# A change to a kernel

A Trainium2 kernel in raw Bass. Each change is traced through the code before it is run; then its result is given, and at the end why.

## The kernel

This version passes the check below. Parts that the changes do not touch are left out, as marked.

~~~python
from contextlib import ExitStack
import concourse.bass as bass
from concourse import mybir
F32 = mybir.dt.float32
BF16 = mybir.dt.bfloat16
I32 = mybir.dt.int32
U32 = mybir.dt.uint32
ALU = mybir.AluOpType
ACT = mybir.ActivationFunctionType
AX = mybir.AxisListType
FEAT = (1, 2, 0)
def build(nc, r_user, r_item, r_his, table_user, table_i1, table_i2, table_i3, w_att1, b_att1,
          w_att2, b_att2, w1, b1, a1, g1, be1, w2, b2, a2, g2, be2, w3, b3, out):
    B, HIST, NF = r_his.shape
    V, D = table_i1.shape
    VU, DU = table_user.shape
    HID = w_att1.shape[0]
    H1, H2 = w1.shape[0], w2.shape[0]
    tables = (table_i1, table_i2, table_i3)
    E = NF * D
    EPS = 1e-8
    ROUND = 1.5 * 2.0 ** 23
    POS = HIST // 2
    POSP = 112
    HI, LO = 40, 25
    MID = LO // 2
    FAR = 2.0 ** 100
    HB = 8
    LP = LO + 1
    HJ, U, W = HB + NF * HI, NF * LP, NF * LO
    TILE, HALF = 128, 64
    TILES = B // TILE
    STEPS = 16
    SLOTS = 32
    PER = 16
    RING = 6
    MH = H1 // 2
    ROUNDS = ((0, 4), (4, 8), (8, 12), (12, 16), (16, 19), (19, 22), (22, 25))
    NR = len(ROUNDS)
    assert HI * LO == V and HJ <= 128 and STEPS * 8 == TILE and 2 * POS == HIST
    with ExitStack() as ctx:
        def sb(name, shape, dt=F32):
            return ctx.enter_context(nc.sbuf_tensor(name, shape, dt))
        def pb(name, shape, dt=F32):
            return ctx.enter_context(nc.psum_tensor(name, shape, dt))
        def sem(name):
            return ctx.enter_context(nc.semaphore(name))
        scoretab_flat = sb("scoretab", [128, 2 * NF * HALF * 3 * LO], BF16)
        scoretab = scoretab_flat[:, :].rearrange("p (h j b k v) -> p h j b k v", h=2, j=NF, b=HALF, k=3)
        scores_flat = sb("scores_b", [HJ, TILE * 3 * LO], BF16)
        scores_b = scores_flat[:, :].rearrange("p (b k v) -> p b k v", k=3, v=LO)
        wsum_ring = sb("wsum_ring", [128, 2, W, TILE // 4])
        weightsum = sb("weightsum", [128, 4, LO, TILE // 4])
        onehot_hi = sb("onehot_hi", [POSP, RING, PER, HJ], BF16)
        onehot_lo = sb("onehot_lo", [POS, 2, PER, NF, LP], BF16)
        scaled_lo = sb("scaled_lo", [POS, 2, PER, 3, U], BF16)
# ... lines 57 to 61 left out
        parts = sb("parts", [POS, 2, PER, 3, 2], BF16)
# ... lines 63 to 78 left out
        table_blk = sb("table_blk", [HJ, LO, NF, D])
# ... lines 80 to 94 left out
        vcol = sb("vcol", [E, 2])
        browseT = sb("browseT", [E, TILE])
        userT = sb("userT", [DU, TILE])
        weights_flat = weightsum[:, :, :, :].rearrange("p w l b -> p (w l b)")
        w1_rows = weights_flat[0:MH, 0:2 * (2 * E + DU)].rearrange("p (m k) -> p m k", m=2)
        wa = weights_flat[0:HID, 2048:2048 + 4 * E].rearrange("p (a j e) -> p a j e", a=4, j=NF)
        wd = weights_flat[0:HID + 1, 2560:2560 + E + 1]
        w2col = weights_flat[0:HID + 1, 2688:2688 + E + 1]
        w1T = sb("w1T", [E, 3, 2, MH])
# ... lines 104 to 110 left out
        x1_rows = nc.dram_tensor("x1_rows", [MH, 2, B], F32).ap()
# ... lines 112 to 116 left out
        tail1 = scoretab_flat[0:MH, :].bitcast(F32)
        gate1 = tail1[:, 0:2 * B].rearrange("p (m b) -> p m b", m=2)
        norm1 = tail1[:, 2 * B:4 * B].rearrange("p (m b) -> p m b", m=2)
        tail2 = wsum_ring[0:H2, :, :, :].rearrange("p a u b -> p (a u b)")
        x2, gate2 = tail2[:, 0:B], tail2[:, B:2 * B]
        norm2 = weightsum[0:H2, :, :, :].rearrange("p a l b -> p (a l b)")[:, 0:B]
        sel = pb("sel", [128, 4, 512])
        wsum_ps = pb("wsum_ps", [128, 2, 512])
        acc = pb("acc", [128, 512])
        misc = pb("misc", [128, 512])
# ... lines 127 to 159 left out
        scaled_ready = sem("scaled_ready")
        wsum_full = sem("wsum_full")
        wsum_copied = sem("wsum_copied")
        scoretab_zero = sem("scoretab_zero")
        scoretab_clear = sem("scoretab_clear")
        scoretab_in = [sem(f"scoretab_in{c}") for c in range(5)]
        weightsum_in = sem("weightsum_in")
        split_full = sem("split_full")
        split_copied = sem("split_copied")
        task_full = sem("task_full")
        task_copied = sem("task_copied")
# ... lines 171 to 181 left out
        out_done = sem("out_done")
        def hi_first(j):
            return HB + j * HI
        def ring_slot(n):
            return n % 5 if n < STEPS - 1 else RING - 1
        def sums_before(k, n):
            return 2 * k - (8 if 5 <= n < STEPS - 1 else 10 if n < 5 else 2 * STEPS - 2)
        def ring_used(k, n):
            return not isinstance(k, int) or sums_before(k, n) > 0
        prologue = (["attw"] + [("tableT", i) for i in range(7)] + [("digit", 1, 0), ("digit", 0, 0), "item", "query",
                                                                    "w1T", "w1uT", "w2T"])
        DIGITS0 = prologue.index(("digit", 0, 0)) + 1
        ITEM0 = prologue.index("item") + 1
        QUERY0 = prologue.index("query") + 1
        def bank(seq):
            b = sel[:, seq % 4, :] if isinstance(seq, int) and seq < len(prologue) else misc[:, :]
            return b, b.bitcast(BF16)
        def split_bank(first, r):
            banks = [acc[:, :], misc[:, :], wsum_ps[:, 0, :]] + [sel[:, i, :] for i in range(4)]
            n = ROUNDS[r][1] - ROUNDS[r][0]
            return (banks[r] if first else acc[:, :])[:, 0:n * TILE].rearrange("p (b l) -> p b l", l=n)
        FIN = ["finish", "layer1"]
        PARTS = 7
        FIN_SLOT = 9
        EVERY = {0: "item", 1: "query", 2: ("digit", 1, 1), 3: ("digit", 0, 1), FIN_SLOT + PARTS - 1: "finish",
                 FIN_SLOT + PARTS: "layer1", 19: "userT", 20: ("digit", 1, 0), 21: ("digit", 0, 0)}
        IN_FIRST = {s: w for s, w in EVERY.items() if w not in FIN}
        IN_LAST = {s: w for s, w in EVERY.items() if w not in ("item", "query", ("digit", 1, 0), ("digit", 0, 0))}
        def tasks_of(t):
            if isinstance(t, int) and t == 0:
                return IN_FIRST
            return IN_LAST if isinstance(t, int) and t == TILES - 1 else EVERY
        def tasks_start(t):
            if isinstance(t, int) and t == 0:
                return len(prologue)
            return (t - 1) * len(EVERY) + (len(prologue) + len(IN_FIRST))
        def task_before(t, slot):
            return tasks_start(t) + sorted(tasks_of(t)).index(slot)
        LAST_FIN = tasks_start(TILES - 1) + len(IN_LAST)
        ROWS = (0, 16, 32, 64, 96, 128)
        CHUNKS = len(ROWS) - 1
        split_at = {}
        for r, (l0, l1) in enumerate(ROUNDS):
            for piece in ("all", 1, 2):
                split_at[7 + len(split_at)] = (r, piece)
        SPLIT_DONE = 3 * NR
        LAG = 5
        AHEAD = 2
        N_SMALL = 2 * NF + 1 + 3 + 8
        EARLY = 3
        RUN = 7
# ... lines 233 to 236 left out
        def _(sp):
            def await_ge(signal, value):
                sp.wait_ge(signal, value)
                if not isinstance(value, int):
                    sp.sem_inc(sp_passed, 1)
# ... lines 242 to 261 left out
            def load_rows(h):
                await_ge(digits_b_ready, 2 * h)
                sp.dma_start(raw[:, :], his_rows[bass.ds(h * 2 * HALF, 2 * HALF), :]).then_inc(raw_in, 16)
            def turn_hi(t, n):
                k = t * STEPS + n
                await_ge(hi_ready, k + 1)
                await_ge(lo_rows_ready, k + 1)
                if not (isinstance(k, int) and k < 4):
                    await_ge(sel_full, 2 * k - 6)
                sp.dma_start(hiT[:, n % 4, 0:PER * POSP].rearrange("p (g l) -> p g l", g=PER),
                             onehot_hi[:, ring_slot(n), :, :].rearrange("p g h -> p (g h)"), transpose=True
                             ).then_inc(hiT_in[n % 4], 16)
            def place_scores(t, c):
                await_ge(split_copied, SPLIT_DONE * (t + 1))
                b0, b1 = ROWS[c], ROWS[c + 1]
                if isinstance(t, int) and t == 0:
                    sp.wait_ge(scoretab_zero, b0 // HALF + 1)
                else:
                    await_ge(sel_full, SLOTS * t - (SLOTS - b1 // 4))
                hb, rows = b0 // HALF, slice(b0 % HALF, b0 % HALF + b1 - b0)
                for j in range(NF):
                    r = slice(hi_first(j), hi_first(j) + HI)
                    sp.dma_start(scoretab[r, hb, j, rows, :, :].rearrange("p b k v -> p (b k v)"),
                                 scores_b[r, b0:b1, :, :].rearrange("p b k v -> p (b k v)")
                                 ).then_inc(scoretab_in[c], 16)
            def keep_x1(t):
                await_ge(task_copied, task_before(t + 1, FIN_SLOT + PARTS) + 1)
                sp.dma_start(x1_rows[:, :, bass.ds(t * TILE, TILE)], x1_tile[:, :, :]).then_inc(x1_out, 16)
            def tile(t, last=False):
                for n in range(STEPS):
                    if n == 14 and not last:
                        place_scores(t + 1, 0)
                    if n + AHEAD < STEPS:
                        turn_hi(t, n + AHEAD)
                    elif not last:
                        turn_hi(t + 1, n + AHEAD - STEPS)
                    if n < 2:
                        place_scores(t, 3 + n)
                    if n in (2, 9) and not last:
                        load_rows(2 * t + 2 + n // 9)
                    if n == 11 and not last and not (isinstance(t, int) and t == 0):
                        keep_x1(t - 1)
                    if n == 11 and last:
                        sp.wait_ge(x1_out, 16 * (TILES - 2))
                        sp.wait_ge(scoretab_in[CHUNKS - 1], TILES * NF * 16)
                        sp.dma_start(x1[:, :, 0:(TILES - 2) * TILE], x1_rows[:, :, 0:(TILES - 2) * TILE]).then_inc(x1_in, 16)
                    if n >= 14 and not last:
                        place_scores(t + 1, n - 13)
# ... lines 310 to 322 left out
        def _(pool):
            n_step = [0]
            def await_ge(signal, value):
                pool.wait_ge(signal, value)
                if not isinstance(value, int):
                    pool.sem_inc(pool_passed, 1)
            def chain(ins):
                n_step[0] += 1
                ins.then_inc(pool_step, 1)
                pool.wait_ge(pool_step, n_step[0])
            def copy_item_ids(t, made):
                pool.tensor_copy(ids_now[:, 0:NF], ids_u[:, bass.ds(t, 1), 0:NF].rearrange("p o f -> p (o f)")
                                 ).then_inc(ids_ready, 1)
                await_ge(ids_ready, made)
            def gather_items(features):
                for j in features:
                    pool.indirect_dma_start(out=item_rows[:, j, :], out_offset=None, in_=tables[FEAT[j]],
                                            in_offset=bass.IndirectOffsetOnAxis(ap=ids_now[:, j:j + 1], axis=0)
                                            ).then_inc(item_rows_in, 16)
            def gather_users(t, made):
                pool.tensor_copy(ids_now[:, NF:NF + 1], ids_u[:, bass.ds(t, 1), NF:NF + 1].rearrange("p o f -> p (o f)")
                                 ).then_inc(ids_ready, 1)
                await_ge(ids_ready, made)
                pool.indirect_dma_start(out=user_rows[:, :], out_offset=None, in_=table_user,
                                        in_offset=bass.IndirectOffsetOnAxis(ap=ids_now[:, NF:NF + 1], axis=0)
                                        ).then_inc(user_rows_in, 16)
# ... lines 349 to 351 left out
                def twice(ap):
                    return ap.unsqueeze(2).to_broadcast([POS, PER, 2])
# ... lines 354 to 370 left out
            def step(t, n, last=False):
                split(t, n)
                if n == 1 and not last:
                    await_ge(task_full, task_before(t, 0) + 1)
                    copy_item_ids(t + 2, 2 * t + 3)
                    gather_items((0,))
                if n == 2 and not last:
                    gather_items((1, 2))
                if n == 3:
                    if not (isinstance(t, int) and t == 0):
                        await_ge(task_full, tasks_start(t) - 2)
                    gather_users(t, 2 * t + (3 if last else 4))
            chain(pool.memset(identf[:, :], 0.0))
            chain(pool.affine_select(out=identf[:, :], in_=identf[:, :], compare_op=ALU.not_equal, fill=1.0,
# ... lines 385 to 421 left out
        def _(pe):
            def await_ge(signal, value):
                pe.wait_ge(signal, value)
                if not isinstance(value, int):
                    pe.sem_inc(pe_passed, 1)
            def hi_columns(s4, g):
                return onehot_hi[0:POS, s4, g, :]
            def read_scores(t, s):
                k = t * SLOTS + s
                if s % 2 == 0:
                    pe.wait_ge(hiT_in[s // 2 % 4], 16 * (t * (STEPS // 4) + s // 8 + 1))
                if 4 * s in ROWS:
                    pe.wait_ge(scoretab_in[ROWS.index(4 * s)], (t + 1) * (NF * 16))
                if not (isinstance(k, int) and k < 2):
                    pe.wait_ge(score_ready, k - 1)
                for c in range(8):
                    b = (s % 16) * 4 + c // 2
                    o = sel[:, 2 * (s % 2) + c // 4, (c % 4) * W:(c % 4 + 1) * W].rearrange("p (j v) -> p j v", j=NF)
                    g = (s % 2) * 8 + c
                    rows = hiT[0:HJ, s // 2 % 4, g * POSP:g * POSP + 128]
                    for i in range(3):
                        mm = pe.matmul(o, rows, scoretab[0:HJ, s // 16, :, b, i, :],
                                       start=(i == 0), stop=(i == 2))
                mm.then_inc(sel_full, 1)
            def add_scores(t, s):
                k = t * SLOTS + s
                n = s // 2
                pe.wait_ge(scaled_ready, t * STEPS + n + 1)
                if not (isinstance(k, int) and k < 2):
                    pe.wait_ge(wsum_copied, k - 1)
                for b in range(4):
                    for i in range(6):
                        g = (s % 2) * 8 + 2 * b + i // 3
                        mm = pe.matmul(wsum_ps[:, s % 2, b * W:(b + 1) * W].rearrange("p (j v) -> p j v", j=NF),
                                       hi_columns(ring_slot(n), g),
                                       scaled_lo[:, n % 2, g, i % 3, :].rearrange("p (j v) -> p j v", j=NF)[:, :, 0:LO],
                                       start=(i == 0), stop=(i == 5))
                mm.then_inc(wsum_full, 1)
# ... lines 460 to 475 left out
            def task(what, seq, t, part=0, parts_n=1):
                def share(items):
                    return items[part * len(items) // parts_n:(part + 1) * len(items) // parts_n]
# ... lines 479 to 514 left out
                elif name == "digit":
                    hb, kind = what[2], what[1]
                    await_ge(digits_b_ready, (t * 2 + hb) * 2 + 2 - kind)
                    src = digits_b[:, kind, :].rearrange("p (l f) -> p f l", f=NF)
                    for j in range(NF):
# ... lines 520 to 525 left out
                    if isinstance(t, int) and t == 0:
                        await_ge(mapq_ready, 1)
                    mm = pe.matmul(misc[0:E + 1, 0:TILE], mapq[:, :], item_now[:, :], start=True, stop=True)
                elif name == "finish":
                    if part == 0:
                        await_ge(weightsum_in, (t + 1) * (4 * NF * 16))
                    for lo in share(range(LO)):
                        mm = pe.matmul(misc[0:E, 0:TILE].rearrange("p (w b) -> p w b", w=4),
                                       table_blk[:, lo, :, :].rearrange("p j e -> p (j e)"),
                                       weightsum[0:HJ, :, lo, :], start=(lo == 0), stop=(lo == LO - 1))
                elif name == "userT":
                    await_ge(user_rows_in, (t + 1) * 16)
                    mm = pe.transpose(misc[0:DU, 0:TILE], user_rows[:, :], identf[:, :])
                elif name == "layer1":
                    items = item_prev[:, :]
                    if isinstance(t, int) and t >= TILES - 2:
                        items = item_last[:, :] if t == TILES - 2 else item_now[0:E, :]
                    for m in range(2):
                        o = misc[0:MH, m * TILE:(m + 1) * TILE]
                        pe.matmul(o, w1T[:, 0, m, :], items, start=True, stop=False)
                        pe.matmul(o, w1T[:, 1, m, :], browseT[:, :], start=False, stop=False)
                        mm = pe.matmul(o, w1T[0:DU, 2, m, :], userT[:, :], start=False, stop=True)
                if part == parts_n - 1:
                    mm.then_inc(task_full, 1)
            def slot(t, s, last=False):
                read_scores(t, s)
                here = tasks_of(t)
                if FIN_SLOT <= s < FIN_SLOT + PARTS:
                    end = FIN_SLOT + PARTS - 1
                    if end in here:
                        task("finish", task_before(t, end), t - 1, s - FIN_SLOT, PARTS)
                elif s in here:
                    what = here[s]
                    of = t
                    if what in ("item", "query", ("digit", 1, 0), ("digit", 0, 0)):
                        of = t + 1
                    elif what == "layer1":
                        of = t - 1
                    task(what, task_before(t, s), of)
                if s >= LAG:
                    add_scores(t, s - LAG)
                elif not (isinstance(t, int) and t == 0):
                    add_scores(t - 1, s - LAG + SLOTS)
                if s in split_at and not last:
                    r, piece = split_at[s]
                    if r == 0 and piece == "first":
                        await_ge(task_copied, task_before(t, 1) + 1)
                    split_piece(r, piece, SPLIT_DONE * (t + 1) + (3 * r + (piece if piece in (1, 2) else 0)))
            pe.wait_ge(const_ready, 1)
# ... lines 575 to 610 left out
        def _(act):
# ... lines 612 to 629 left out
                act.dma_start(par2[:, i:i + 1], v.rearrange("(p o) -> p o", o=1)).then_inc(small_in, 16)
                n_small += 1
            assert n_small == N_SMALL
            def copy_sums(t, s):
                act.wait_ge(wsum_full, t * SLOTS + s + 1)
                k = t * 4 + s // 8
                if s % 8 == 0 and not (isinstance(k, int) and k < 2):
                    act.wait_ge(weightsum_in, NF * 16 * (k - 1))
                act.activation(wsum_ring[:, (s // 8) % 2, :, 4 * (s % 8):4 * (s % 8) + 4]
                               .rearrange("p u b -> p b u"),
                               wsum_ps[:, s % 2, 0:4 * W].rearrange("p (b u) -> p b u", b=4), ACT.Copy
                               ).then_inc(wsum_copied, 1)
            def split_copy(r, stage, full, first=False):
                act.wait_ge(split_full, full)
                act.activation(scores_b[:, :, stage, slice(*ROUNDS[r])], split_bank(first, r), ACT.Copy
                               ).then_inc(split_copied, 1)
            def task(what, seq, t):
                misc, misc_b = bank(seq)
                act.wait_ge(task_full, seq + 1)
                name = what if isinstance(what, str) else what[0]
                if name == "attw":
                    act.activation(vcol[:, :], misc[0:E, 0:2], ACT.Copy).then_inc(vcol_ready, 1)
                    act.activation(mapq[0:E, E:E + 1], misc[0:E, 0:1], ACT.Copy)
                    ins = act.activation(mapq[E:E + 1, :], misc[E:E + 1, 2:E + 3], ACT.Copy)
                elif name == "tableT":
                    i = what[1]
                    w = min(4, LO - 4 * i)
                    ins = act.activation(tableT[0:E, 4 * i:4 * i + w, :].rearrange("p l h -> p (l h)"),
                                         misc[0:E, 0:w * HJ], ACT.Copy)
                elif name == "w1T":
                    ins = act.activation(w1T[:, 0:2, :, :].rearrange("p g m h -> p (g m h)"), misc[0:E, 0:4 * MH], ACT.Copy)
                elif name == "w1uT":
                    ins = act.activation(w1T[0:DU, 2, :, :].rearrange("p m h -> p (m h)"), misc[0:DU, 0:2 * MH], ACT.Copy)
                elif name == "w2T":
                    ins = act.activation(w2T[:, :, :].rearrange("p m h -> p (m h)"), misc[0:MH, 0:2 * H2], ACT.Copy)
                elif name == "digit":
                    kind, hb = what[1], what[2]
                    if not (isinstance(t, int) and t == 0):
                        if kind == 1:
                            act.wait_ge(hi_ready, (t - 1) * STEPS + 8 * hb + 8)
                        else:
                            act.wait_ge(lo_ready, (t - 1) * STEPS + 8 * hb + 8)
                    src = misc_b[0:POS, 0:2 * NF * HALF]
                    ins = act.activation(digits[:, hb, kind, :, :, :].rearrange("p g j d -> p j g d"),
                                         src.rearrange("p (j g) -> p j g", j=NF).unsqueeze(3)
                                         .to_broadcast([POS, NF, 2 * HALF, 2]), ACT.Copy)
                elif name == "item":
                    if not (isinstance(t, int) and t <= 1):
                        act.activation(item_prev[:, :], item_last[:, :], ACT.Copy).then_inc(item_kept, 1)
                        act.wait_ge(item_kept, 2 * t - 2)
                    if not (isinstance(t, int) and t == 0):
                        act.activation(item_last[:, :], item_now[0:E, :], ACT.Copy).then_inc(item_kept, 1)
                        act.wait_ge(item_kept, 2 * t - 1)
                    ins = act.activation(item_now[0:E, :], misc[0:E, 0:TILE], ACT.Copy)
                elif name == "query":
                    ins = act.activation(queryT[:, :], misc[0:E + 1, 0:TILE], ACT.Copy)
                elif name == "finish":
                    ins = act.activation(browseT[:, :], misc[0:E, 0:TILE], ACT.Copy)
                elif name == "userT":
                    ins = act.activation(userT[:, :], misc[0:DU, 0:TILE], ACT.Copy)
                elif name == "layer1":
                    direct = isinstance(t, int) and t >= TILES - 2
                    if direct:
                        act.wait_ge(scoretab_in[CHUNKS - 1], TILES * NF * 16)
                    for m in range(2):
                        o = x1[:, m, t * TILE:(t + 1) * TILE] if direct else x1_tile[:, m, :]
                        ins = act.activation(o, misc[0:MH, m * TILE:(m + 1) * TILE], ACT.Identity, bias=par1[:, 0, m:m + 1])
                ins.then_inc(task_copied, 1)
            def collect_sums(t, w, j):
                k = 4 * t + w
                if j == 0:
                    act.wait_ge(wsum_copied, 8 * k + 8)
                    if not (isinstance(k, int) and k < 1):
                        act.wait_ge(weightsum_in, NF * 16 * k)
                    if w == 0 and not (isinstance(t, int) and t == 0):
                        act.wait_ge(task_full, task_before(t, FIN_SLOT + PARTS - 1) + 1)
                r = slice(hi_first(j) if j else 0, hi_first(j) + HI)
                act.dma_start(weightsum[r, w, :, :].rearrange("p l b -> p (l b)"),
                              wsum_ring[r, w % 2, j * LO:(j + 1) * LO, :].rearrange("p l b -> p (l b)")
                              ).then_inc(weightsum_in, 16)
            def scale_raw(h):
                act.wait_ge(raw_in, 16 * (h + 1))
                act.activation(raw_f[:, :], raw[:, :], ACT.Identity, bias=offset[:, :], scale=1.0 / LO
                               ).then_inc(raw_f_ready, 1)
            def lo_rows(t, n):
                k = t * STEPS + n
                hb, g0 = n // 8, (n % 8) * PER
                if n in (0, 8):
                    if isinstance(t, int) and t == 0 and n == 0:
                        act.wait_ge(task_copied, DIGITS0)
                    elif n == 0:
                        act.wait_ge(task_copied, tasks_start(t))
                    else:
                        act.wait_ge(task_copied, task_before(t, 3) + 1)
                if ring_used(k, n):
                    act.wait_ge(wsum_full, sums_before(k, n))
                low = digits[:, hb, 0, g0:g0 + PER, :, 0]
                rows = onehot_hi[0:POS, ring_slot(n), :, 1:1 + 2 * NF].rearrange("p g (j i) -> p g j i", i=2)
                act.activation(rows[:, :, :, 0], low, ACT.Identity, bias=centre[:, :])
                act.activation(rows[:, :, :, 1], low, ACT.Square, bias=centre[:, :]).then_inc(lo_rows_ready, 1)
            def slot(t, s, last=False):
                here = tasks_of(t)
                if s in here:
                    what = here[s]
                    of = t
                    if what in ("item", "query", ("digit", 1, 0), ("digit", 0, 0)):
                        of = t + 1
                    elif what in FIN:
                        of = t - 1
                    task(what, task_before(t, s), of)
                if s >= LAG:
                    copy_sums(t, s - LAG)
                elif not (isinstance(t, int) and t == 0):
                    copy_sums(t - 1, s - LAG + SLOTS)
                ahead = s // 2 + AHEAD
                if s % 2 == 0 and ahead < STEPS:
                    lo_rows(t, ahead)
                elif s % 2 == 0 and not last:
                    lo_rows(t + 1, ahead - STEPS)
                if s in (4, 5, 6) and not (isinstance(t, int) and t == 0):
                    collect_sums(t - 1, 3, s - 4)
                for w, first in enumerate((16, 20, 28)):
                    if first <= s < first + NF:
                        collect_sums(t, w, s - first)
                if s in (8, 23) and not last:
                    scale_raw(2 * t + 2 + s // 23)
                if s == SLOTS - 2 and not last and not (isinstance(t, int) and t == 0):
                    act.wait_ge(x1_out, 16 * t)
                if s in split_at and split_at[s][1] != "first" and not last:
                    r, piece = split_at[s]
                    stage = piece if piece in (1, 2) else 0
                    if r == 0 and stage == 0:
                        for c in range(CHUNKS):
                            act.wait_ge(scoretab_in[c], (t + 1) * (NF * 16))
                    split_copy(r, stage, SPLIT_DONE * (t + 1) + (3 * r + stage + 1))
# ... lines 765 to 783 left out
            for s in range(SLOTS):
                slot(TILES - 1, s, last=True)
            for s in range(SLOTS - LAG, SLOTS):
                copy_sums(TILES - 1, s)
            for j in range(NF):
                collect_sums(TILES - 1, 3, j)
            for i, what in enumerate(FIN):
                task(what, LAST_FIN + i, TILES - 1)
            act.wait_ge(dve_tail, 1)
# ... lines 793 to 808 left out
            for q in range(4):
                c = slice(q * 512, (q + 1) * 512)
                act.activation(gate2[:, c], x2[:, c], ACT.Sigmoid, bias=dice[0:H2, 2, 4:5], scale=dice[0:H2, 2, 3:4])
                act.activation(norm2[:, c], x2[:, c], ACT.Identity, bias=dice[0:H2, 2, 4:5],
                               scale=dice[0:H2, 2, 3:4]).then_inc(gate_ready, 1)
            for q in range(4):
                act.wait_ge(head_full, 4 + q + 1)
# ... lines 816 to 818 left out
        def _(dve):
            def onehot_high(t, n):
                k = t * STEPS + n
                hb, g0 = n // 8, (n % 8) * PER
                if n == 0:
                    dve.wait_ge(task_copied, DIGITS0 - 1 if isinstance(t, int) and t == 0 else tasks_start(t) - 1)
                elif n == 8:
                    dve.wait_ge(task_copied, task_before(t, 2) + 1)
                if ring_used(k, n):
                    dve.wait_ge(wsum_full, sums_before(k, n))
                dve.tensor_tensor(onehot_hi[0:POS, ring_slot(n), :, HB:].rearrange("p g (j v d) -> p g j v d", j=NF, d=2),
                                  digits[:, hb, 1, g0:g0 + PER, :, :].unsqueeze(3)
                                  .to_broadcast([POS, PER, NF, HI // 2, 2]),
                                  iota_hi[:, :].rearrange("p (v d) -> p v d", d=2).unsqueeze(1).unsqueeze(1)
                                  .to_broadcast([POS, PER, NF, HI // 2, 2]),
                                  ALU.is_equal).then_inc(hi_ready, 1)
            def onehot_low(t, n):
                k = t * STEPS + n
                hb, g0 = n // 8, (n % 8) * PER
                if n == 0:
                    dve.wait_ge(task_copied, DIGITS0 if isinstance(t, int) and t == 0 else tasks_start(t))
                elif n == 8:
                    dve.wait_ge(task_copied, task_before(t, 3) + 1)
                if not (isinstance(k, int) and k < 2):
                    dve.wait_ge(scaled_ready, k - 1)
                dve.tensor_tensor(onehot_lo[:, n % 2, :, :, :].rearrange("p q j (v d) -> p (q j) v d", d=2),
                                  digits[:, hb, 0, g0:g0 + PER, :, :].rearrange("p g j d -> p (g j) d").unsqueeze(2)
                                  .to_broadcast([POS, PER * NF, LP // 2, 2]),
                                  iota_lo[:, :].rearrange("p (v d) -> p v d", d=2).unsqueeze(1)
                                  .to_broadcast([POS, PER * NF, LP // 2, 2]),
                                  ALU.is_equal).then_inc(lo_ready, 1)
            def pick(t, s):
                k = t * SLOTS + s
                n = s // 2
                g0 = (s % 2) * 8
                dve.wait_ge(sel_full, k + 1)
                dve.tensor_reduce(score_j[:, n % 2, g0:g0 + 8, :].rearrange("p (q c) j -> p q (c j)", q=2),
                                  sel[0:POS, 2 * (s % 2):2 * (s % 2) + 2, 0:4 * W].rearrange("p q (c v) -> p q c v", v=LO),
                                  AX.X, ALU.max).then_inc(score_ready, 1)
# ... lines 858 to 958 left out
            def chain(ins):
                tail_n[0] += 1
                ins.then_inc(dve_tail_pre, 1)
                dve.wait_ge(dve_tail_pre, tail_n[0])
            def moments(x, rows, m0, m1, q0):
                for m in range(m0, m1):
                    for q in range(q0, 4):
                        ins = dve.bn_stats(stats[0:rows, m, q, :], x(m)[:, q * 512:(q + 1) * 512])
                chain(ins)
                for m in range(m0, m1):
                    ins = dve.bn_aggr(mv[0:rows, m, :], stats[0:rows, m, :, :].rearrange("p q s -> p (q s)"))
                chain(ins)
                dve.tensor_scalar(dice[0:rows, m0:m1, 0], mv[0:rows, m0:m1, 1], float(B) / (B - 1), EPS,
                                  ALU.mult, ALU.add).then_inc(dve_tail, 1)
            def affine(rows, m0, m1, gamma, beta, alpha):
                d = dice[0:rows, m0:m1, :]
                dve.tensor_scalar(d[:, :, 5], alpha, -1.0, 1.0, ALU.mult, ALU.add)
                chain(dve.reciprocal(d[:, :, 2], d[:, :, 1]))
                chain(dve.tensor_tensor(d[:, :, 3], d[:, :, 2], gamma, ALU.mult))
                chain(dve.tensor_tensor(d[:, :, 6], mv[0:rows, m0:m1, 0], d[:, :, 3], ALU.mult))
                dve.tensor_tensor(d[:, :, 4], beta, d[:, :, 6], ALU.subtract).then_inc(dve_tail, 1)
# ... lines 980 to 999 left out
_INS = ['r_user', 'r_item', 'r_rec_his', 'L0_rec_table_user', 'L0_rec_table_i1', 'L0_rec_table_i2',
# ... lines 1001 to 1003 left out
def kernel(**inputs):
# ... lines 1005 to 1009 left out
    for name in _INS:
        a = np.ascontiguousarray(inputs[name])
        arrays[f"in_{name}_dram"] = a
        args.append(nc.dram_tensor(f"in_{name}_dram", a.shape, mybir.dt.from_np(a.dtype), kind="ExternalInput").ap())
    rows = inputs["r_user"].shape[0]
    out = nc.dram_tensor("out_0_dram", (rows,), F32, kind="ExternalOutput").ap()
# ... lines 1016 to 1019 left out
~~~

## The check

Each version is built for the chip and then run in the instruction-level simulator with its race detector on. The run must end, and the outputs must be finite and agree with the reference within bounds. A version can fail by a data race, a semaphore race, a deadlock, NaN or inf, wrong values, a read of memory that it has not written, or a refusal by the build. The simulator fills memory that was never written with NaN and refuses most reads of bytes that still belong to an earlier tile.

## Change 1, to the kernel above

~~~diff
--- before.py
+++ after.py
@@ -33,7 +33,7 @@
     STEPS = 16
     SLOTS = 32
     PER = 16
-    RING = 6
+    RING = 8
     MH = H1 // 2
     ROUNDS = ((0, 4), (4, 8), (8, 12), (12, 16), (16, 19), (19, 22), (22, 25))
     NR = len(ROUNDS)
@@ -49,8 +49,7 @@
         scoretab = scoretab_flat[:, :].rearrange("p (h j b k v) -> p h j b k v", h=2, j=NF, b=HALF, k=3)
         scores_flat = sb("scores_b", [HJ, TILE * 3 * LO], BF16)
         scores_b = scores_flat[:, :].rearrange("p (b k v) -> p b k v", k=3, v=LO)
-        wsum_ring = sb("wsum_ring", [128, 2, W, TILE // 4])
-        weightsum = sb("weightsum", [128, 4, LO, TILE // 4])
+        weightsum = sb("weightsum", [128, LO, TILE])
         onehot_hi = sb("onehot_hi", [POSP, RING, PER, HJ], BF16)
         onehot_lo = sb("onehot_lo", [POS, 2, PER, NF, LP], BF16)
         scaled_lo = sb("scaled_lo", [POS, 2, PER, 3, U], BF16)
@@ -95,7 +94,7 @@
         vcol = sb("vcol", [E, 2])
         browseT = sb("browseT", [E, TILE])
         userT = sb("userT", [DU, TILE])
-        weights_flat = weightsum[:, :, :, :].rearrange("p w l b -> p (w l b)")
+        weights_flat = weightsum[:, :, :].rearrange("p l b -> p (l b)")
         w1_rows = weights_flat[0:MH, 0:2 * (2 * E + DU)].rearrange("p (m k) -> p m k", m=2)
         wa = weights_flat[0:HID, 2048:2048 + 4 * E].rearrange("p (a j e) -> p a j e", a=4, j=NF)
         wd = weights_flat[0:HID + 1, 2560:2560 + E + 1]
@@ -117,9 +116,9 @@
         tail1 = scoretab_flat[0:MH, :].bitcast(F32)
         gate1 = tail1[:, 0:2 * B].rearrange("p (m b) -> p m b", m=2)
         norm1 = tail1[:, 2 * B:4 * B].rearrange("p (m b) -> p m b", m=2)
-        tail2 = wsum_ring[0:H2, :, :, :].rearrange("p a u b -> p (a u b)")
+        tail2 = onehot_hi[0:H2, :, :, :].rearrange("p r g h -> p (r g h)").bitcast(F32)
         x2, gate2 = tail2[:, 0:B], tail2[:, B:2 * B]
-        norm2 = weightsum[0:H2, :, :, :].rearrange("p a l b -> p (a l b)")[:, 0:B]
+        norm2 = weightsum[0:H2, :, :].rearrange("p l b -> p (l b)")[:, 0:B]
         sel = pb("sel", [128, 4, 512])
         wsum_ps = pb("wsum_ps", [128, 2, 512])
         acc = pb("acc", [128, 512])
@@ -163,7 +162,6 @@
         scoretab_zero = sem("scoretab_zero")
         scoretab_clear = sem("scoretab_clear")
         scoretab_in = [sem(f"scoretab_in{c}") for c in range(5)]
-        weightsum_in = sem("weightsum_in")
         split_full = sem("split_full")
         split_copied = sem("split_copied")
         task_full = sem("task_full")
@@ -183,11 +181,11 @@
         def hi_first(j):
             return HB + j * HI
         def ring_slot(n):
-            return n % 5 if n < STEPS - 1 else RING - 1
-        def sums_before(k, n):
-            return 2 * k - (8 if 5 <= n < STEPS - 1 else 10 if n < 5 else 2 * STEPS - 2)
-        def ring_used(k, n):
-            return not isinstance(k, int) or sums_before(k, n) > 0
+            return n % RING
+        def sums_before(k):
+            return 2 * (k - RING + 1)
+        def ring_used(k):
+            return not isinstance(k, int) or k >= RING
         prologue = (["attw"] + [("tableT", i) for i in range(7)] + [("digit", 1, 0), ("digit", 0, 0), "item", "query",
                                                                     "w1T", "w1uT", "w2T"])
         DIGITS0 = prologue.index(("digit", 0, 0)) + 1
@@ -200,11 +198,12 @@
             banks = [acc[:, :], misc[:, :], wsum_ps[:, 0, :]] + [sel[:, i, :] for i in range(4)]
             n = ROUNDS[r][1] - ROUNDS[r][0]
             return (banks[r] if first else acc[:, :])[:, 0:n * TILE].rearrange("p (b l) -> p b l", l=n)
-        FIN = ["finish", "layer1"]
-        PARTS = 7
-        FIN_SLOT = 9
-        EVERY = {0: "item", 1: "query", 2: ("digit", 1, 1), 3: ("digit", 0, 1), FIN_SLOT + PARTS - 1: "finish",
-                 FIN_SLOT + PARTS: "layer1", 19: "userT", 20: ("digit", 1, 0), 21: ("digit", 0, 0)}
+        FIN = ["finish_b", "layer1"]
+        SPANS = {"finish_b": (6, 9), "layer1": (15, 3), "finish_a": (27, 5)}
+        LAST = {what: first + parts - 1 for what, (first, parts) in SPANS.items()}
+        EVERY = {0: "item", 1: "query", 2: ("digit", 1, 1), 3: ("digit", 0, 1), LAST["finish_b"]: "finish_b",
+                 LAST["layer1"]: "layer1", 19: "userT", 20: ("digit", 1, 0), 21: ("digit", 0, 0),
+                 LAST["finish_a"]: "finish_a"}
         IN_FIRST = {s: w for s, w in EVERY.items() if w not in FIN}
         IN_LAST = {s: w for s, w in EVERY.items() if w not in ("item", "query", ("digit", 1, 0), ("digit", 0, 0))}
         def tasks_of(t):
@@ -217,6 +216,12 @@
             return (t - 1) * len(EVERY) + (len(prologue) + len(IN_FIRST))
         def task_before(t, slot):
             return tasks_start(t) + sorted(tasks_of(t)).index(slot)
+        def digits_copied(t, kind, hb):
+            if hb:
+                return task_before(t, 3 - kind) + 1
+            if isinstance(t, int) and t == 0:
+                return DIGITS0 - kind
+            return task_before(t - 1, 21 - kind) + 1
         LAST_FIN = tasks_start(TILES - 1) + len(IN_LAST)
         ROWS = (0, 16, 32, 64, 96, 128)
         CHUNKS = len(ROWS) - 1
@@ -226,7 +231,7 @@
                 split_at[7 + len(split_at)] = (r, piece)
         SPLIT_DONE = 3 * NR
         LAG = 5
-        AHEAD = 2
+        AHEAD = 3
         N_SMALL = 2 * NF + 1 + 3 + 8
         EARLY = 3
         RUN = 7
@@ -285,7 +290,7 @@
                                  scores_b[r, b0:b1, :, :].rearrange("p b k v -> p (b k v)")
                                  ).then_inc(scoretab_in[c], 16)
             def keep_x1(t):
-                await_ge(task_copied, task_before(t + 1, FIN_SLOT + PARTS) + 1)
+                await_ge(task_copied, task_before(t + 1, LAST["layer1"]) + 1)
                 sp.dma_start(x1_rows[:, :, bass.ds(t * TILE, TILE)], x1_tile[:, :, :]).then_inc(x1_out, 16)
             def tile(t, last=False):
                 for n in range(STEPS):
@@ -378,7 +383,7 @@
                     gather_items((1, 2))
                 if n == 3:
                     if not (isinstance(t, int) and t == 0):
-                        await_ge(task_full, tasks_start(t) - 2)
+                        await_ge(task_full, task_before(t - 1, 19) + 1)
                     gather_users(t, 2 * t + (3 if last else 4))
             chain(pool.memset(identf[:, :], 0.0))
             chain(pool.affine_select(out=identf[:, :], in_=identf[:, :], compare_op=ALU.not_equal, fill=1.0,
@@ -526,13 +531,14 @@
                     if isinstance(t, int) and t == 0:
                         await_ge(mapq_ready, 1)
                     mm = pe.matmul(misc[0:E + 1, 0:TILE], mapq[:, :], item_now[:, :], start=True, stop=True)
-                elif name == "finish":
+                elif name in ("finish_a", "finish_b"):
+                    half = 0 if name == "finish_a" else 1
                     if part == 0:
-                        await_ge(weightsum_in, (t + 1) * (4 * NF * 16))
+                        await_ge(wsum_copied, t * SLOTS + (half + 1) * (SLOTS // 2))
                     for lo in share(range(LO)):
-                        mm = pe.matmul(misc[0:E, 0:TILE].rearrange("p (w b) -> p w b", w=4),
-                                       table_blk[:, lo, :, :].rearrange("p j e -> p (j e)"),
-                                       weightsum[0:HJ, :, lo, :], start=(lo == 0), stop=(lo == LO - 1))
+                        mm = pe.matmul(misc[0:E, 0:HALF], table_blk[:, lo, :, :].rearrange("p j e -> p (j e)"),
+                                       weightsum[0:HJ, lo, half * HALF:(half + 1) * HALF],
+                                       start=(lo == 0), stop=(lo == LO - 1))
                 elif name == "userT":
                     await_ge(user_rows_in, (t + 1) * 16)
                     mm = pe.transpose(misc[0:DU, 0:TILE], user_rows[:, :], identf[:, :])
@@ -540,27 +546,30 @@
                     items = item_prev[:, :]
                     if isinstance(t, int) and t >= TILES - 2:
                         items = item_last[:, :] if t == TILES - 2 else item_now[0:E, :]
-                    for m in range(2):
+                    for m, g in share([(m, g) for m in range(2) for g in range(3)]):
                         o = misc[0:MH, m * TILE:(m + 1) * TILE]
-                        pe.matmul(o, w1T[:, 0, m, :], items, start=True, stop=False)
-                        pe.matmul(o, w1T[:, 1, m, :], browseT[:, :], start=False, stop=False)
-                        mm = pe.matmul(o, w1T[0:DU, 2, m, :], userT[:, :], start=False, stop=True)
+                        if g == 0:
+                            mm = pe.matmul(o, w1T[:, 0, m, :], items, start=True, stop=False)
+                        elif g == 1:
+                            mm = pe.matmul(o, w1T[:, 1, m, :], browseT[:, :], start=False, stop=False)
+                        else:
+                            mm = pe.matmul(o, w1T[0:DU, 2, m, :], userT[:, :], start=False, stop=True)
                 if part == parts_n - 1:
                     mm.then_inc(task_full, 1)
             def slot(t, s, last=False):
                 read_scores(t, s)
                 here = tasks_of(t)
-                if FIN_SLOT <= s < FIN_SLOT + PARTS:
-                    end = FIN_SLOT + PARTS - 1
-                    if end in here:
-                        task("finish", task_before(t, end), t - 1, s - FIN_SLOT, PARTS)
+                spread = [what for what, (first, parts) in SPANS.items() if first <= s < first + parts]
+                if spread:
+                    what, = spread
+                    first, parts = SPANS[what]
+                    if LAST[what] in here:
+                        task(what, task_before(t, LAST[what]), t - 1 if what in FIN else t, s - first, parts)
                 elif s in here:
                     what = here[s]
                     of = t
                     if what in ("item", "query", ("digit", 1, 0), ("digit", 0, 0)):
                         of = t + 1
-                    elif what == "layer1":
-                        of = t - 1
                     task(what, task_before(t, s), of)
                 if s >= LAG:
                     add_scores(t, s - LAG)
@@ -632,13 +641,11 @@
             assert n_small == N_SMALL
             def copy_sums(t, s):
                 act.wait_ge(wsum_full, t * SLOTS + s + 1)
-                k = t * 4 + s // 8
-                if s % 8 == 0 and not (isinstance(k, int) and k < 2):
-                    act.wait_ge(weightsum_in, NF * 16 * (k - 1))
-                act.activation(wsum_ring[:, (s // 8) % 2, :, 4 * (s % 8):4 * (s % 8) + 4]
-                               .rearrange("p u b -> p b u"),
-                               wsum_ps[:, s % 2, 0:4 * W].rearrange("p (b u) -> p b u", b=4), ACT.Copy
-                               ).then_inc(wsum_copied, 1)
+                for j, p0, p1 in ((2, 64, 128), (1, 32, 64), (1, 64, hi_first(2)), (0, 0, hi_first(1))):
+                    ins = act.activation(weightsum[p0:p1, :, 4 * s:4 * s + 4].rearrange("p l b -> p b l"),
+                                         wsum_ps[p0:p1, s % 2, 0:4 * W].rearrange("p (b j l) -> p b j l", b=4, j=NF)[:, :, j, :],
+                                         ACT.Copy)
+                ins.then_inc(wsum_copied, 1)
             def split_copy(r, stage, full, first=False):
                 act.wait_ge(split_full, full)
                 act.activation(scores_b[:, :, stage, slice(*ROUNDS[r])], split_bank(first, r), ACT.Copy
@@ -683,8 +690,9 @@
                     ins = act.activation(item_now[0:E, :], misc[0:E, 0:TILE], ACT.Copy)
                 elif name == "query":
                     ins = act.activation(queryT[:, :], misc[0:E + 1, 0:TILE], ACT.Copy)
-                elif name == "finish":
-                    ins = act.activation(browseT[:, :], misc[0:E, 0:TILE], ACT.Copy)
+                elif name in ("finish_a", "finish_b"):
+                    b0 = 0 if name == "finish_a" else HALF
+                    ins = act.activation(browseT[:, b0:b0 + HALF], misc[0:E, 0:HALF], ACT.Copy)
                 elif name == "userT":
                     ins = act.activation(userT[:, :], misc[0:DU, 0:TILE], ACT.Copy)
                 elif name == "layer1":
@@ -695,18 +703,6 @@
                         o = x1[:, m, t * TILE:(t + 1) * TILE] if direct else x1_tile[:, m, :]
                         ins = act.activation(o, misc[0:MH, m * TILE:(m + 1) * TILE], ACT.Identity, bias=par1[:, 0, m:m + 1])
                 ins.then_inc(task_copied, 1)
-            def collect_sums(t, w, j):
-                k = 4 * t + w
-                if j == 0:
-                    act.wait_ge(wsum_copied, 8 * k + 8)
-                    if not (isinstance(k, int) and k < 1):
-                        act.wait_ge(weightsum_in, NF * 16 * k)
-                    if w == 0 and not (isinstance(t, int) and t == 0):
-                        act.wait_ge(task_full, task_before(t, FIN_SLOT + PARTS - 1) + 1)
-                r = slice(hi_first(j) if j else 0, hi_first(j) + HI)
-                act.dma_start(weightsum[r, w, :, :].rearrange("p l b -> p (l b)"),
-                              wsum_ring[r, w % 2, j * LO:(j + 1) * LO, :].rearrange("p l b -> p (l b)")
-                              ).then_inc(weightsum_in, 16)
             def scale_raw(h):
                 act.wait_ge(raw_in, 16 * (h + 1))
                 act.activation(raw_f[:, :], raw[:, :], ACT.Identity, bias=offset[:, :], scale=1.0 / LO
@@ -715,14 +711,9 @@
                 k = t * STEPS + n
                 hb, g0 = n // 8, (n % 8) * PER
                 if n in (0, 8):
-                    if isinstance(t, int) and t == 0 and n == 0:
-                        act.wait_ge(task_copied, DIGITS0)
-                    elif n == 0:
-                        act.wait_ge(task_copied, tasks_start(t))
-                    else:
-                        act.wait_ge(task_copied, task_before(t, 3) + 1)
-                if ring_used(k, n):
-                    act.wait_ge(wsum_full, sums_before(k, n))
+                    act.wait_ge(task_copied, digits_copied(t, 0, hb))
+                if ring_used(k):
+                    act.wait_ge(wsum_full, sums_before(k))
                 low = digits[:, hb, 0, g0:g0 + PER, :, 0]
                 rows = onehot_hi[0:POS, ring_slot(n), :, 1:1 + 2 * NF].rearrange("p g (j i) -> p g j i", i=2)
                 act.activation(rows[:, :, :, 0], low, ACT.Identity, bias=centre[:, :])
@@ -746,11 +737,6 @@
                     lo_rows(t, ahead)
                 elif s % 2 == 0 and not last:
                     lo_rows(t + 1, ahead - STEPS)
-                if s in (4, 5, 6) and not (isinstance(t, int) and t == 0):
-                    collect_sums(t - 1, 3, s - 4)
-                for w, first in enumerate((16, 20, 28)):
-                    if first <= s < first + NF:
-                        collect_sums(t, w, s - first)
                 if s in (8, 23) and not last:
                     scale_raw(2 * t + 2 + s // 23)
                 if s == SLOTS - 2 and not last and not (isinstance(t, int) and t == 0):
@@ -785,8 +771,6 @@
                 slot(TILES - 1, s, last=True)
             for s in range(SLOTS - LAG, SLOTS):
                 copy_sums(TILES - 1, s)
-            for j in range(NF):
-                collect_sums(TILES - 1, 3, j)
             for i, what in enumerate(FIN):
                 task(what, LAST_FIN + i, TILES - 1)
             act.wait_ge(dve_tail, 1)
@@ -820,12 +804,10 @@
             def onehot_high(t, n):
                 k = t * STEPS + n
                 hb, g0 = n // 8, (n % 8) * PER
-                if n == 0:
-                    dve.wait_ge(task_copied, DIGITS0 - 1 if isinstance(t, int) and t == 0 else tasks_start(t) - 1)
-                elif n == 8:
-                    dve.wait_ge(task_copied, task_before(t, 2) + 1)
-                if ring_used(k, n):
-                    dve.wait_ge(wsum_full, sums_before(k, n))
+                if n in (0, 8):
+                    dve.wait_ge(task_copied, digits_copied(t, 1, hb))
+                if ring_used(k):
+                    dve.wait_ge(wsum_full, sums_before(k))
                 dve.tensor_tensor(onehot_hi[0:POS, ring_slot(n), :, HB:].rearrange("p g (j v d) -> p g j v d", j=NF, d=2),
                                   digits[:, hb, 1, g0:g0 + PER, :, :].unsqueeze(3)
                                   .to_broadcast([POS, PER, NF, HI // 2, 2]),
@@ -835,10 +817,8 @@
             def onehot_low(t, n):
                 k = t * STEPS + n
                 hb, g0 = n // 8, (n % 8) * PER
-                if n == 0:
-                    dve.wait_ge(task_copied, DIGITS0 if isinstance(t, int) and t == 0 else tasks_start(t))
-                elif n == 8:
-                    dve.wait_ge(task_copied, task_before(t, 3) + 1)
+                if n in (0, 8):
+                    dve.wait_ge(task_copied, digits_copied(t, 0, hb))
                 if not (isinstance(k, int) and k < 2):
                     dve.wait_ge(scaled_ready, k - 1)
                 dve.tensor_tensor(onehot_lo[:, n % 2, :, :, :].rearrange("p q j (v d) -> p (q j) v d", d=2),
~~~

### Trace

1. Hunks in order.
 - RING goes 6 to 8. wsum_ring is removed and weightsum becomes [128, LO, TILE]. weights_flat and norm2 are re-viewed, and tail2 moves onto onehot_hi.
 - weightsum_in is removed. ring_slot, sums_before and ring_used are rewritten.
 - "finish" splits into finish_a (slots 27..31) and finish_b (6..14). layer1 spreads over 15..17. digits_copied is new, and AHEAD goes 2 to 3.
 - keep_x1 and gather_users use new counts. The PE task and slot code follow SPANS.
 - copy_sums writes weightsum directly with four activations. The ACT task gains half copies, and collect_sums goes with its waits on wsum_copied, weightsum_in and task_full. lo_rows, onehot_high and onehot_low use the new waits.

2. Space and views. wsum_ring gave 2*75*32*4 = 19200 B per partition, and onehot_hi grows by 2*16*128*2 = 8192 B, so SBUF shrinks. weightsum still holds 25*128 = 3200 floats, so wd and w2col, from 2560 and 2688, keep the same places. tail2 has 8*16*128 bf16 = 8192 floats, and 2B = 4096 are used (four chunks of 512 make B = 2048). It has 112 partitions; H2 is not printed.

3. Ring. Step k uses slot k % 8, since STEPS is 16. Reuse waits for `2 * (k - RING + 1)`: k = 8 gives 2, both sums of step 0, and k = 15 gives 16, steps 0..7. Those adds follow the PE reads that waited hiT_in, so the transpose out of the slot has also landed. Can this block? At ACT slot 2n, lo_rows for k+3 needs 2k-8 sums. PE reaches sum index 2k-9 at slot 2k-4, before it needs step k+3.

4. hiT has four slots and AHEAD is 3. turn_hi waits sel_full 2k-6, the reads of step k-4. SP at n = 1 issues turn_hi(t,4) before place_scores(t,4), whose wait is on all reads of tile t-1. At n = 14 place_scores(t+1,0) waits for the splits, which end at slot 27. Steps up to (t,15) were issued by n = 12, so PE can get there. No cycle.

5. Task numbering. Sorted EVERY is 0,1,2,3,14,17,19,20,21,31, ten entries; the first tile has eight. With a symbolic t equal to 1, task_before(t-1,20) gives P+8-10+7 = P+5, where P is the prologue length. The integer form with IN_FIRST gives P+5 as well. For slot 19 both give P+4, so gather_users waits P+5, correct. digits_copied(0,1,0) is DIGITS0-1. hb = 1 maps kind 1 to slot 2 and kind 0 to slot 3, as EVERY does. The half-0 digits are copied at slots 20 and 21, and lo_rows(t+1,0) comes at slot 26.

6. Are digits overwritten early? The slot-21 copy waits lo_ready t*16+8. ACT's own last read of that half, lo_rows(t,7), is at slot 8, and its result has passed through SP and PE before task_full arrives. Ordered.

7. weightsum, now a single buffer. finish_a(t) waits wsum_copied 32t+16, which copy_sums(t,15) reaches at ACT slot 20; PE asks at 27. finish_b(t) waits 32t+32, reached at ACT slot 4 of t+1; PE asks at slot 6. The reverse: copy_sums(t+1,0) overwrites columns 0..3 after wsum_full 32(t+1)+1. PE raises that at slot 5 of t+1, after the finish_a matmuls in program order. copy_sums(t+1,16) writes column 64 after the add at slot 21, and finish_b ends at 14. The concurrent accesses are disjoint: finish_b reads columns 64..127 while copies write 0..39. The first write also follows the PE prologue reads of the weight views.

8. Which rows result? Writes are j=2 to 64..128, j=1 to 32..64 and 64..88, and j=0 to 0..48. The final owner is 0..47 j=0, 48..87 j=1, 88..127 j=2, matching hi_first. Input and output both iterate b then l, with shapes [p,4,25]. Starts are 0, 32 and 64, with 48, 32, and 64 or 24 partitions. ScalarE may read PSUM and write fp32 to SBUF.

9. Overlapping writes on ACT: rows 64..87 are written by the first and third activation, rows 32..47 by the second and fourth, with no wait. Does the result hold? The Trainium skill's PSUM page calls the ScalarE queue strict FIFO; its Vector page reports stale same-engine reads after writes, including a ScalarE accumulator used as a scale. These pairs are write after write, not a read of fresh data. The kernel does guard a same-engine read-then-write with item_kept, so the race detector may be strict here. The skill does not say how two unwaited writes by one ScalarE are ordered at memory. This stays open as a possible B; nothing printed proves that it fires.

10. PSUM. wsum_copied is raised by the last of the four reads, and PE waits k-1 before reusing the bank, so ACT and PE are on different banks of wsum_ps. In misc the spans 6..14, 15..17 and 27..31 contain no other task. layer1 shares are (0,0)(0,1), then (0,2)(1,0), then (1,1)(1,2). The m=1 start clears the bits only after m=0 has finished, so no sum is lost. finish_a and finish_b each complete one group and are copied to their own half of browseT.

11. browseT and items. finish_a(t) is copied after task_full at slot 31, and layer1(t-1) read browseT at 15..17. item_prev changes only at slot 0 of the next tile. layer1's need for the finish_b copy rests on the wait at the head of PE's task, which is left out. keep_x1 comes after layer1's copy at slot 17, and turn_hi(t,14) is already issued. ACT's final FIN loop now runs finish_b and layer1; finish_a for the last tile is in IN_LAST.

12. Left out: the fills of the constant onehot_hi columns and padding rows, and the prologue loops over AHEAD. No verdict rests on them. The tail's x2 in onehot_hi has a left-out writer; a layer-2 result comes from PE after its last read of the ring.

13. Weighing: counts, reuse distances and row ownership all close. The riskiest new access is the single-buffered weightsum, closed by `act.wait_ge(wsum_full, t * SLOTS + s + 1)`. The remaining doubt is the unwaited overlapping ACT writes, a possible data race. The forecast leans to a pass.

Verdict before the run: it passes the check (chance of passing: 66 in 100).

### Result

The version failed with a data race.

~~~text
RaceCondition: Single-core race (core 0)
WRITE(weightsum) without proper synchronization with prior op WRITE(weightsum) which is Activation instruction #77, but this WRITE is only synchronized with Activation instructions through #71.
Prior Instruction I-19639 : ACT Activation wait:S[wsum_full]>=1 out=[dt.float32@weightsum_set+204800:[[3200, 64], [1, 4], [128, 25]]] in=[dt.float32@wsum_ps_set+65586:[[1024, 64], [75, 4], [1, 25]], 0, 1, 0] func=ActivationFunctionType.Copy 
Current Instruction I-19641 : ACT Activation out=[dt.float32@weightsum_set+204800:[[3200, 24], [1, 4], [128, 25]]] in=[dt.float32@wsum_ps_set+65561:[[1024, 24], [75, 4], [1, 25]], 0, 1, 0] func=ActivationFunctionType.Copy 
~~~

## Trying a fix

Step 9 of the trace left this open. #77, the first activation, writes `weightsum` partitions 64..127 for j=2. The current instruction, the third, rewrites 24 of them, 64..87, for j=1, while ACT is synchronized only through #71. The second and fourth activations repeat the slip on partitions 32..47.

~~~diff
--- before.py
+++ after.py
@@ -160,4 +160,5 @@
         wsum_full = sem("wsum_full")
         wsum_copied = sem("wsum_copied")
+        sums_laid = sem("sums_laid")
         scoretab_zero = sem("scoretab_zero")
         scoretab_clear = sem("scoretab_clear")
@@ -642,8 +643,12 @@
             def copy_sums(t, s):
                 act.wait_ge(wsum_full, t * SLOTS + s + 1)
-                for j, p0, p1 in ((2, 64, 128), (1, 32, 64), (1, 64, hi_first(2)), (0, 0, hi_first(1))):
+                for i, (j, p0, p1) in enumerate(((2, 64, 128), (1, 32, 64), (1, 64, hi_first(2)), (0, 0, hi_first(1)))):
+                    if i == 2:
+                        act.wait_ge(sums_laid, 2 * (t * SLOTS + s + 1))
                     ins = act.activation(weightsum[p0:p1, :, 4 * s:4 * s + 4].rearrange("p l b -> p b l"),
                                          wsum_ps[p0:p1, s % 2, 0:4 * W].rearrange("p (b j l) -> p b j l", b=4, j=NF)[:, :, j, :],
                                          ACT.Copy)
+                    if i < 2:
+                        ins.then_inc(sums_laid, 1)
                 ins.then_inc(wsum_copied, 1)
             def split_copy(r, stage, full, first=False):
~~~

Each call raises `sums_laid` twice, so `2 * (t * SLOTS + s + 1)` holds exactly when its first two activations have completed. Both overlapping pairs are then ordered, and the wait cannot block, since its increments stand ahead of it on ACT. One semaphore replaces the removed `weightsum_in`; the count ends at 1024. The first message stopped the run early, so a later fault in left-out tail or prologue lines could still show. A pass is likely. Chance of passing: 79 in 100.

The patched version passed the check.

The run confirms that one wait on `sums_laid` closes both overlapping pairs and that no later fault was hidden behind them; the patched version was not run on a chip. It cures the fault and keeps the direct writes to `weightsum`. It gives up the overlap of the third activation with the first two; its wait for the second, on disjoint rows, is more order than that pair needs. No other printed place needs mending.

## Why change 1 failed

The rule comes from the message: issue order on ACT does not order overlapping writes for this check; a wait or an explicit drain has to. Before the change, `copy_sums` made one activation per call, and `collect_sums` moved disjoint rows by DMA, so one sum had no overlapping writes. The Trainium skill's PSUM page calls ScalarE's queue strict FIFO, and its Vector page reports stale reads after writes, so harm on a chip is unclear.

The trace in hindsight. Step 9 found the right place and both pairs, then left them open with "nothing printed proves that it fires", and step 13 wrote that row ownership all closes. The final owner of the rows in step 8 depends on the very write order that was in doubt.

The assumption was that queue order might satisfy the detector for two writes. The printed code argued against it. In the "item" task ACT waits on its own `item_kept` between reading `item_last` and overwriting it, and Pool and DVE use `chain` to wait on their own steps. The patched version follows the same pattern and passes.

With a certain overlap in every call, the doubt should have outweighed the other closures. The ring, task and slot counts in steps 3 to 7 hold, and the passing run agrees with them.

To carry over. When one write is split into several on ACT, Pool or DVE, intersect their partition and column ranges; if any overlap, look for a wait or an explicit drain between them, since this check does not accept queue order there.
